# A change to a kernel

A Trainium2 kernel in raw Bass. Each change is traced through the code before it is run; then its result is given, and at the end why.

## The inputs

From the reference program:

~~~python
kernel_name = 'mk_gnn_resnorm_d2_gnn_r64_2f5480'
~~~

The reference program's inputs, by name, type and shape:

~~~text
x: float32 [50000, 128]
src: int32 [12500]
dst: int32 [12500]
edge_attr_128: float32 [12500, 128]
edge_type_8: int32 [12500]
L0_gnn_W_node: float32 [128, 128]
L0_gnn_b_node: float32 [128]
L0_gnn_W_edge: float32 [128, 128]
L0_gnn_b_edge: float32 [128]
L0_gnn_W_msg: float32 [128, 128]
L0_gnn_b_msg: float32 [128]
L1_gnn_W: float32 [2, 8, 128, 128]
L1_gnn_att_q: float32 [2, 128, 1]
L1_gnn_att_k: float32 [2, 128, 1]
L1_gnn_bias: float32 [2, 128]
~~~

## The kernel

This version passes the check below. Parts that the changes do not touch are left out, as marked.

~~~python
from contextlib import ExitStack
import concourse.bass as bass
from concourse import mybir
ALU = mybir.AluOpType
ACT = mybir.ActivationFunctionType
AX = mybir.AxisListType
F32 = mybir.dt.float32
BF16 = mybir.dt.bfloat16
I32 = mybir.dt.int32
U8 = mybir.dt.uint8
P = 128
EPS = 1e-5
SLOPE = 0.2
BIG = 1.0e30
SKIP = 1.0e6
G = 7
class Tally:
    def __init__(self, eng, sem):
        self.eng, self.sem, self.n = eng, sem, 0
    def of(self, ins):
        ins.then_inc(self.sem, 1)
        self.n += 1
        return ins
    def wait(self, n=None):
        self.eng.wait_ge(self.sem, self.n if n is None else n)
    def step(self, ins):
        self.of(ins)
        self.wait()
def graph_layers(nc, x, src, dst, ea, typ, w_node, b_node, w_edge, b_edge, w_msg, b_msg, w_rel, att_q,
                 att_k, bias, out):
    N, D = x.shape
    E = src.shape[0]
    R = w_rel.shape[1]
    TL = -(-E // P)
    NG = TL // G
    EP = P * TL
    QF, LAST = E // P, E % P
    GD = G * D
    HALVES = ((0, 512), (512, GD))
    SL = TL
    SC = SL // 2
    assert SL == 2 * SC
    FULL, REST = E // SL, E % SL
    assert D == P and TL % G == 0 and NG % 2 == 0 and QF == TL - 1 and 0 < LAST < P
    assert FULL == P - 1 and 0 < REST < SL
    BR = 10
    BC = N // P // BR
    BREM = N - BC * BR * P
    assert BREM <= P and (N // P) % BR == 0
    SLOTS = 3
    K_A = 3
    K_H = [K_A + NG, K_A + NG + 1 + 13]
    K_M = [K_H[0] + 1, K_H[1] + 2]
    K_E = [K_H[1], BC + 1]
    END = NG * (R - 1)
    TURN = [0] + [5 * g - 1 - max(0, g - NG + 3) for g in range(1, NG)]
    HA = 8
    N0 = (TURN[HA - 1] + 4, TURN[NG - 1] + 4)
    PIECES = 8
    STORE = [n + 2 * (PIECES - 1) for n in N0]
    SUMS = [STORE[0] + 5 + 4 * g for g in range(HA)]
    for g in range(HA, NG):
        SUMS.append(max(SUMS[-1] + 4, STORE[1] + 5, (g + 1) * (R - 1) + (4 if g < NG - 1 else 2)))
    SPARE = HA - 1
    SPREAD = [max(STORE[g >= HA], (g + 1) * (R - 1)) for g in range(NG - 1)]
    SPREAD.append(max(STORE[1], SUMS[SPARE]) + 1)
    REFILLS = [g for g in range(NG) if g != SPARE] + [SPARE]
    SLOTS_ALL = SUMS[-1] + 10
    CARRIES = ("keys", "turn", "turn", "max", None, "sum", "whole", None)
    W = 2 * BR + 2 * G
    XD, XS = 2 * BR, 2 * BR + G
    assert 0 < K_E[1] - K_M[1] < NG and SUMS[HA] > STORE[1] + 2
    x1_table = nc.dram_tensor("x1_table", (EP, D), F32).ap()
    h1_table = nc.dram_tensor("h1_table", (EP, D), F32).ap()
    typ_rows = nc.dram_tensor("typ_rows", (TL, P), U8).ap()
    same_rows = nc.dram_tensor("same_rows", (TL, P), U8).ap()
    alpha_rows = nc.dram_tensor("alpha_rows", (TL, P), F32).ap()
    with ExitStack() as ctx:
        def sb(name, shape, dt=F32):
            return ctx.enter_context(nc.sbuf_tensor(name, shape, dt))
        def sem(name):
            return ctx.enter_context(nc.semaphore(name))
        xs = sb("xs", [P, TL, D])
        ys = sb("ys", [P, TL, D])
        xd = sb("xd", [P, TL, D])
        work = sb("work", [P, 2, GD])
        stage = sb("stage", [P, SLOTS * BR * D])
        opT = sb("opT", [P, 2, GD])
        typB = sb("typB", [P, 2, GD], U8)
        sameB = sb("sameB", [P, 2, GD], U8)
        wr = sb("wr", [P, R, D])
        q8c = sb("q8c", [P, TL, R])
        q8r = sb("q8r", [TL, R, P])
        mixed = sb("mixed", [P, 2, P])
        identS = sb("identS", [P, P + 2])
        carryF = sb("carryF", [TL, TL])
        carryB = sb("carryB", [TL, TL])
        relu_row = sb("relu_row", [P, 2, P])
        turn = sb("turn", [P, P + 1])
        far = sb("far", [1, TL])
        hotE = sb("hot_edges", [P, TL, R], U8)
        wqk = sb("wqk", [P, 2, 2 * R])
        qk = sb("qk", [P, 2, 2])
        bcol = sb("bcol", [P, 8])
        first = sb("first", [P, 2])
        tail = sb("tail", [P, 1])
        skip = sb("skip", [P, 1])
# ... lines 108 to 111 left out
        outI = sb("outI", [P, TL], I32)
        posI = sb("posI", [P, TL], I32)
        src1 = sb("src1", [P, TL])
        rcpC = sb("rcpC", [P, TL])
# ... lines 116 to 124 left out
        ps_y = ctx.enter_context(nc.psum_tensor("ps_y", [P, 2, 1024], F32))
        ps_t = ctx.enter_context(nc.psum_tensor("ps_t", [P, 1024], F32))
        ps_k = ctx.enter_context(nc.psum_tensor("ps_k", [P, 512], F32))
        ps_s = ctx.enter_context(nc.psum_tensor("ps_s", [P, 512], F32))
# ... lines 129 to 137 left out
        def scr(n, width=1):
            return xd[:, S0 + n:S0 + n + width, :].rearrange("p a b -> p (a b)")
# ... lines 140 to 153 left out
        def slot(c):
            b = c % SLOTS
            return stage[:, b * BR * D:(b + 1) * BR * D].rearrange("p (r d) -> p r d", d=D)
        def grp(t, g):
            return t[:, g * G:g * G + G, :]
        def cols_of(t, g):
            return grp(t, g).rearrange("p a b -> p (a b)")
        def grpc(t, g):
            return t[:, g * G:g * G + G]
        def masked(n):
            return work[:, n % 3, :] if n % 3 < 2 else opT[:, 0, :]
        def alpha_home(g):
            return cols_of(xs, SPARE if g == NG - 1 else g)
        def back(t):
            return ps_s[:, t * P:(t + 1) * P] if t < 4 else ps_k[:, (t - 4) * P:(t - 3) * P]
        def wide(ap, n):
            return ap.unsqueeze(2).to_broadcast([ap.shape[0], ap.shape[1], n])
        def mid(ap, n):
            return ap.unsqueeze(1).to_broadcast([ap.shape[0], n, ap.shape[1]])
        src_in = sem("src_in"); idx_in = sem("idx_in"); par_in = sem("par_in"); w0_in = sem("w0_in"); w1_in = sem("w1_in")
        ea_in = [sem(f"ea_in{c}") for c in range(NG // 2)]
        flags_out = sem("flags_out"); srcB_in = sem("srcB_in")
        typB_in = [sem(f"typB_in{u}") for u in range(2)]
        sameB_in = [sem(f"sameB_in{u}") for u in range(2)]
        bulk_in = [sem(f"bulk_in{b}") for b in range(SLOTS)]
        bulk_out = [sem(f"bulk_out{b}") for b in range(SLOTS)]
        xs_in = [[sem(f"xs_in{j}{u}") for u in range(2)] for j in range(3)]
        xd_in = [sem(f"xd_in{u}") for u in range(2)]
        tab_out = [[sem(f"tab_out{j}{u}") for u in range(2)] for j in range(2)]
        rows_out = sem("rows_out")
        skips = sem("skips"); consts = sem("consts"); fills = sem("fills")
        src_f = sem("src_f"); src_T = sem("src_T"); src_r = sem("src_r"); flags_f = sem("flags_f")
        dst_f = sem("dst_f"); dst_T = sem("dst_T"); dst_r = sem("dst_r")
        diag_r = sem("diag_r"); diag_p = sem("diag_p"); deg_r = sem("deg_r"); deg_T = sem("deg_T")
        wmT_p = sem("wmT_p"); wmT_s = sem("wmT_s"); wrT_p = sem("wrT_p"); wrT_s = sem("wrT_s")
        bsum_r = sem("bsum_r"); mix_p = sem("mix_p"); mix_s = sem("mix_s"); c_r = sem("c_r")
        wqk_p = sem("wqk_p"); wqk_s = sem("wqk_s"); prol_d = sem("prol_d")
        pro = sem("dve_steps")
        b_sum = sem("b_sum"); b_sd = sem("b_sd"); b_rs = sem("b_rs"); b_norm1 = sem("b_norm1"); b_norm2 = sem("b_norm2")
        p_step = sem("p_step"); p_row = sem("p_row"); p_ready = sem("p_ready")
        a_T = sem("a_T"); a_Ts = sem("a_Ts"); a_msg = sem("a_msg"); a_ys = sem("a_ys"); a_scan = sem("a_scan")
        a_norm = sem("a_norm")
        x_T = sem("x_T"); x_used = sem("x_used")
        f_sum = sem("f_sum"); f_sd = sem("f_sd"); f_rs = sem("f_rs")
        f_rows = [sem(f"f_rows{j}") for j in range(3)]
        f_q = [sem(f"f_q{j}") for j in range(2)]; f_qs = [sem(f"f_qs{j}") for j in range(2)]
        q_T = sem("q_T"); q_used = sem("q_used")
        cy_in = sem("cy_in"); cy_ps = sem("cy_ps")
        w_diff = sem("w_diff")
        m_T = [sem(f"m_T{j}") for j in range(2)]; m_Ts = [sem(f"m_Ts{j}") for j in range(2)]
        m_mask = [sem(f"m_mask{j}") for j in range(2)]; m_used = [sem(f"m_used{j}") for j in range(2)]
        m_ys = [sem(f"m_ys{j}") for j in range(2)]
        k_s = [sem(f"k_s{j}") for j in range(2)]; k_c = [sem(f"k_c{j}") for j in range(2)]
        s_arg = [sem(f"s_arg{j}") for j in range(2)]; s_exp = [sem(f"s_exp{j}") for j in range(2)]
        s_alpha = [sem(f"s_alpha{j}") for j in range(2)]
        al_out = sem("al_out"); al_in = [sem(f"al_in{g}") for g in range(NG)]
        g_mul = [sem(f"g_mul{j}") for j in range(2)]
        g_scan = [sem(f"g_scan{j}") for j in range(2)]; g_act = [sem(f"g_act{j}") for j in range(2)]
        g_T = [sem(f"g_T{j}") for j in range(2)]; last_used = sem("last_used")
        refill = sem("refill")
        x_bulk = x[0:BC * BR * P].rearrange("(p r) d -> p r d", p=P)
        o_bulk = out[0:BC * BR * P].rearrange("(p r) d -> p r d", p=P)
        x1_rows = x1_table.rearrange("(t p) d -> p t d", p=P)
        h1_rows = h1_table.rearrange("(t p) d -> p t d", p=P)
        src_pad = src.unsqueeze(0)
        typ_flat = typ_rows.rearrange("t p -> (t p)").unsqueeze(0)
        same_flat = same_rows.rearrange("t p -> (t p)").unsqueeze(0)
        alpha_flat = alpha_rows.rearrange("t p -> (t p)").unsqueeze(0)
        Q16 = QF // 16 * 16
        BLOCKS = ((0, Q16), (Q16, QF))
        WHOLE = ((0, 112), (112, FULL))
        N_IDX = 4 + 3 + 3 + 3 + 3 + 2
        N_PAR = 15
        block = ctx.enter_context(nc.Block())
        @block.sync
        def _(sp):
            def load_rows(dest, v, s):
                for lo, hi in BLOCKS:
                    sp.dma_start(dest[lo:hi, :], v[lo * P:hi * P].rearrange("(t p) -> t p", p=P)).then_inc(s, 16)
                sp.dma_start(dest[QF:TL, 0:LAST], v[QF * P:E].unsqueeze(0)).then_inc(s, 16)
            def src_spread(g):
                if (g + 1) * GD <= E:
                    sp.dma_start(srcB, src_pad[:, g * GD:(g + 1) * GD].to_broadcast([P, GD])).then_inc(srcB_in, 16)
                    return
                real = E - g * GD
                sp.dma_start(srcB[:, 0:real], src_pad[:, g * GD:E].to_broadcast([P, real])).then_inc(srcB_in, 16)
                sp.dma_start(srcB[:, real:GD], src_pad[:, 0:GD - real].to_broadcast([P, GD - real])).then_inc(srcB_in, 16)
            def same_spread(n):
                g = n % NG
                sp.dma_start(sameB[:, n % 2, :], same_flat[:, g * GD:(g + 1) * GD].to_broadcast([P, GD])).then_inc(sameB_in[n % 2], 16)
            def typ_spread(n):
                g = n % NG
                sp.dma_start(typB[:, n % 2, :], typ_flat[:, g * GD:(g + 1) * GD].to_broadcast([P, GD])).then_inc(typB_in[n % 2], 16)
            def edges(c):
                t0_, t1_ = 2 * c * G, min(2 * (c + 1) * G, QF)
                sp.dma_start(ys[:, t0_:t1_, :], ea[t0_ * P:t1_ * P].rearrange("(t p) d -> p t d", p=P)).then_inc(ea_in[c], 16)
                if t1_ == QF:
                    sp.dma_start(ys[0:LAST, QF, :], ea[QF * P:E]).then_inc(ea_in[c], 16)
                    sp.dma_start(ys[LAST:P, QF, :], ea[0:P - LAST]).then_inc(ea_in[c], 16)
            def bulk_step(k):
                b = (k - 1) % SLOTS
                sp.wait_ge(b_norm2, k)
                sp.dma_start(o_bulk[:, (k - 1) * BR:k * BR, :], slot(b)).then_inc(bulk_out[b], 16)
                if k + SLOTS - 1 > BC:
                    return
                sp.wait_ge(bulk_out[b], 16 * ((k - 1) // SLOTS + 1))
                if k + SLOTS - 1 == BC:
                    sp.dma_start(slot(b)[0:BREM, 0, :], x[BC * BR * P:N]).then_inc(bulk_in[b], 16)
                    return
                c = k + SLOTS - 1
                sp.dma_start(slot(b), x_bulk[:, c * BR:(c + 1) * BR, :]).then_inc(bulk_in[b], 16)
            load_rows(srcR, src, src_in)
            sp.dma_start(srcR[QF:TL, LAST:P], src[0:P - LAST].unsqueeze(0)).then_inc(src_in, 16)
            src_spread(0)
            sp.wait_ge(fills, 5)
            load_rows(dstR, dst, idx_in)
            sp.dma_start(prevR[0:1, 1:P], dst[0:P - 1].unsqueeze(0)).then_inc(idx_in, 16)
            sp.dma_start(prevR[1:QF, :], dst[P - 1:QF * P - 1].rearrange("(t p) -> t p", p=P)).then_inc(idx_in, 16)
            sp.dma_start(prevR[QF:TL, 0:LAST], dst[QF * P - 1:E - 1].unsqueeze(0)).then_inc(idx_in, 16)
            for lo, hi in BLOCKS:
                sp.dma_start(nextR[lo:hi, :], dst[lo * P + 1:hi * P + 1].rearrange("(t p) -> t p", p=P)).then_inc(idx_in, 16)
            sp.dma_start(nextR[QF:TL, 0:LAST - 1], dst[QF * P + 1:E].unsqueeze(0)).then_inc(idx_in, 16)
            for lo, hi in WHOLE:
                sp.dma_start(dstS[lo:hi, :], dst[lo * SL:hi * SL].rearrange("(p t) -> p t", t=SL)).then_inc(idx_in, 16)
            sp.dma_start(dstS[FULL:P, 0:REST], dst[FULL * SL:E].unsqueeze(0)).then_inc(idx_in, 16)
            for lo, hi in WHOLE:
                sp.dma_start(aboveS[lo + 1:hi + 1, :], dst[lo * SL:hi * SL].rearrange("(p t) -> p t", t=SL)).then_inc(idx_in, 16)
            load_rows(typR, typ, idx_in)
            sp.dma_start(typR[QF:TL, LAST:P], typ[0:P - LAST].unsqueeze(0)).then_inc(idx_in, 16)
            edges(0)
            for c in range(2):
                sp.dma_start(slot(c), x_bulk[:, c * BR:(c + 1) * BR, :]).then_inc(bulk_in[c], 16)
            sp.wait_ge(flags_f, 1)
            sp.dma_start(typ_rows, typ8).then_inc(flags_out, 16)
            sp.dma_start(same_rows, same8).then_inc(flags_out, 16)
            sp.wait_ge(p_step, 1)
            src_spread(1)
            sp.wait_ge(flags_out, 32)
            same_spread(0)
            same_spread(1)
            for c in range(2, SLOTS):
                sp.dma_start(slot(c), x_bulk[:, c * BR:(c + 1) * BR, :]).then_inc(bulk_in[c], 16)
            for k in range(1, K_A):
                bulk_step(k)
            edges(1)
            typ_spread(0)
            typ_spread(1)
            for g in range(NG + 1):
                if 0 < g < NG - 1:
                    sp.wait_ge(p_step, g + 1)
                    src_spread(g + 1)
                if g % 2 and g // 2 + 2 < NG // 2:
                    edges(g // 2 + 2)
                if g < NG:
                    sp.wait_ge(a_scan, g + 1)
                    same_spread(g + 2)
                if g:
                    sp.wait_ge(f_rows[0], g)
                    sp.dma_start(grp(x1_rows, g - 1), grp(xd, g - 1)).then_inc(tab_out[0][(g - 1) % 2], 16)
                    bulk_step(K_A + g - 1)
                if g == NG - 1:
                    sp.wait_ge(p_ready, 1)
                    sp.dma_start(wr[:], w_rel[0].rearrange("r f g -> f r g")).then_inc(w0_in, 16)
            def alpha_store(j, half):
                sp.wait_ge(s_alpha[j], half + 1)
                if half:
                    for g in range(HA):
                        sp.wait_ge(al_in[g], 16 * (j + 1))
                    sp.dma_start(alpha_rows, lg).then_inc(al_out, 16)
                else:
                    sp.dma_start(alpha_rows[0:HA * G, :], lg[0:HA * G, :]).then_inc(al_out, 16)
                sp.wait_ge(al_out, 16 * (2 * j + half + 1))
            def alpha_spread(j, g):
                if g < NG - 1:
                    sp.wait_ge(m_used[j], (g + 1) * (R - 1))
                else:
                    sp.wait_ge(g_mul[j], SPARE + 1)
                sp.dma_start(alpha_home(g), alpha_flat[:, g * GD:(g + 1) * GD].to_broadcast([P, GD])).then_inc(al_in[g], 16)
            def sums_step(j, g):
                sp.wait_ge(g_scan[j], g + 1)
                n = (1 + j) * NG + g + 2
                if n < 3 * NG:
                    same_spread(n)
            def h1_store(g):
                sp.wait_ge(f_rows[1], g + 1)
                sp.dma_start(grp(h1_rows, g), grp(ys, g)).then_inc(tab_out[1][g % 2], 16)
            for j in range(2):
                for k in range(K_H[j], K_M[j] - 1):
                    bulk_step(k)
                for n in range(SLOTS_ALL):
                    g, r = n // (R - 1), n % (R - 1) + 1
                    if r == 4 and K_M[j] + g <= K_E[j]:
                        bulk_step(K_M[j] + g - 1)
                    if n in STORE:
                        alpha_store(j, STORE.index(n))
                    for s in range(NG):
                        if SPREAD[s] == n:
                            alpha_spread(j, s)
                        if SUMS[s] == n:
                            sums_step(j, s)
                        if j == 0 and SUMS[s] + 4 == n:
                            h1_store(s)
                    if g < NG and r == R - 1:
                        m = j * NG + g + 2
                        if m < 2 * NG:
                            sp.wait_ge(m_mask[j], (g + 1) * (R - 1))
                            typ_spread(m)
                        if j == 1 and K_M[j] + g == K_E[j]:
                            sp.wait_ge(b_norm2, BC + 1)
                            sp.dma_start(out[BC * BR * P:N], slot(BC)[0:BREM, 0, :]).then_inc(bulk_out[BC % SLOTS], 16)
                    if j == 0 and n == END:
                        sp.wait_ge(m_used[0], END)
                        sp.dma_start(wr[:], w_rel[1].rearrange("r f g -> f r g")).then_inc(w1_in, 16)
        @block.gpsimd
        def _(pool):
            nc.gpsimd.memset(dstR, N).then_inc(fills, 1)
            nc.gpsimd.memset(prevR, -1).then_inc(fills, 1)
            nc.gpsimd.memset(nextR, -1).then_inc(fills, 1)
            nc.gpsimd.memset(dstS, N).then_inc(fills, 1)
            nc.gpsimd.memset(aboveS, -1).then_inc(fills, 1)
            nc.gpsimd.memset(ones, 1.0).then_inc(consts, 1)
            nc.gpsimd.memset(epsc[:], EPS).then_inc(consts, 1)
            nc.gpsimd.memset(identS[:], 0.0).then_inc(consts, 1)
            nc.gpsimd.memset(turn[:], 0.0).then_inc(consts, 1)
            nc.gpsimd.memset(skip[:], 0.0).then_inc(consts, 1)
            pool.wait_ge(consts, 5)
            nc.gpsimd.affine_select(out=skip[:], in_=skip[:], compare_op=ALU.is_ge, fill=-BIG,
                                    base=HA * G - 1, pattern=[[0, 1]], channel_multiplier=-1).then_inc(skips, 1)
            nc.gpsimd.affine_select(out=identS[:], in_=identS[:], compare_op=ALU.not_equal, fill=1.0, base=1,
                                    pattern=[[-1, P + 2]], channel_multiplier=1).then_inc(consts, 1)
            def gather(g, buf, table, idx, sems, bound=None, first=None):
                u = g % 2
                if g >= 2:
                    pool.wait_ge(sems[u], 16 * G * (g // 2))
                for t in range(g * G, g * G + G):
                    if first is not None:
                        behind(g, first + t - g * G)
                    extra = {} if bound is None else dict(bounds_check=bound, oob_is_err=False)
                    nc.gpsimd.indirect_dma_start(
                        out=buf[:, t, :], out_offset=None, in_=table,
                        in_offset=bass.IndirectOffsetOnAxis(ap=idx[:, t:t + 1], axis=0), **extra).then_inc(sems[u], 16)
            def behind(g, n):
                i = g - 2
                if g == 0:
                    if n == G:
                        pool.wait_ge(mix_p, 1)
                    elif n == G + 1:
                        pool.wait_ge(cy_ps, 1)
                    elif n == G + 3:
                        pool.wait_ge(deg_T, 1)
                    elif n == G + 5:
                        pool.wait_ge(wqk_p, 1)
                elif g == 1:
                    if n < 2:
                        pool.wait_ge(a_T, n + 1)
                    elif n == G - 1:
                        pool.wait_ge(a_msg, 1)
                    elif n == G + 1:
                        pool.wait_ge(p_row, 1)
                elif i < 1:
                    return
                elif n == 0:
                    pool.wait_ge(a_T, 3 * i + 2)
                elif n == 2:
                    pool.wait_ge(x_T, i + 1)
                elif n == 4:
                    pool.wait_ge(a_T, 3 * i + 3)
                elif n == G + 3:
                    pool.wait_ge(a_msg, i + 2)
                elif n == G + 5:
                    pool.wait_ge(a_T, 3 * i + 4)
                elif n == 2 * G - 1:
                    pool.wait_ge(f_q[0], i)
            pool.wait_ge(src_r, 1)
            for g in range(NG):
                if g == 1:
                    pool.wait_ge(c_r, 1)
                elif g:
                    pool.wait_ge(a_scan, g - 1)
                gather(g, xs, x, srcI, xs_in[0], first=0)
                if g == 0:
                    pool.wait_ge(dst_r, 1)
                elif g == 1:
                    pool.wait_ge(a_ys, 1)
                if g * G + G > S0 and (g - 1) * G + G <= S0:
                    pool.wait_ge(prol_d, 1)
                    pool.wait_ge(flags_out, 32)
                    pool.wait_ge(mix_s, 2)
                    pool.wait_ge(wqk_s, 1)
                gather(g, xd, x, dstG, xd_in, first=G)
            for j in range(2):
                pool.wait_ge(p_ready, 1)
                for u in range(2):
                    pool.wait_ge(tab_out[j][u], 16 * NG // 2)
                for g in range(NG):
                    pool.wait_ge((a_norm, refill)[j], g + 1 if j == 0 else REFILLS.index(g) + 1)
                    gather(g, xs, (x1_table, h1_table)[j], posI, xs_in[j + 1], EP - 1)
            for b in range(SLOTS):
                pool.wait_ge(bulk_out[b], 16 * len(range(b, BC + 1, SLOTS)))
            for g in range(NG):
                pool.wait_ge(f_rows[2], g + 1)
                for t in range(g * G, g * G + G):
                    if g == NG - 1:
                        pool.wait_ge(f_rows[2], t - g * G + NG)
                    nc.gpsimd.indirect_dma_start(
                        out=out, out_offset=bass.IndirectOffsetOnAxis(ap=outI[:, t:t + 1], axis=0),
                        in_=xd[:, t, :], in_offset=None, bounds_check=N - 1, oob_is_err=False).then_inc(rows_out, 16)
            pool.wait_ge(rows_out, 16 * TL)
        @block.tensor
        def _(pe):
            identQ = ident[0:TL, 0:TL]
            pe.wait_ge(consts, 6)
            pe.wait_ge(src_f, 1)
            pe.transpose(ps_s[:, 0:TL], srcF, identQ).then_inc(src_T, 1)
            pe.wait_ge(dst_f, 1)
            pe.transpose(ps_t[:, 512:512 + TL], dstF, identQ)
            pe.transpose(ps_t[:, 512 + P:512 + P + TL], outF, identQ).then_inc(dst_T, 1)
            pe.wait_ge(diag_r, 1)
            pe.matmul(ps_k[0:TL, P:P + 2 * TL], ones[0:TL, 0:TL], diags, start=True, stop=True).then_inc(diag_p, 1)
            pe.wait_ge(par_in, 16 * N_PAR)
            pe.transpose(ps_t[:, 0:P], w_sm[:, 0, :], ident).then_inc(wmT_p, 1)
            for a in range(2 * R):
                mm = pe.transpose(ps_y[:, a // R, a % R * P:(a % R + 1) * P], w_all[:, a, :], ident)
            mm.then_inc(wrT_p, 1)
            pe.wait_ge(wmT_s, 1)
            pe.matmul(ps_t[:, P:2 * P], w_sm[:, 1, :], w_mT, start=True, stop=True)
            pe.matmul(ps_t[:, 2 * P:3 * P], w_sm[:, 2, :], w_mT, start=True, stop=True)
            pe.wait_ge(bsum_r, 1)
            pe.matmul(ps_t[:, 3 * P:3 * P + 1], w_mT, bcol[:, 2:3], start=True, stop=True).then_inc(mix_p, 1)
            uses = [0]
            def carry_product(mat, rhs, n):
                uses[0] += 1
                pe.wait_ge(cy_in, uses[0])
                pe.matmul(ps_s[0:TL, 0:n], mat[:], rhs, start=True, stop=True).then_inc(cy_ps, 1)
            def carry_turn():
                uses[0] += 1
                pe.wait_ge(cy_in, uses[0])
                pe.transpose(ps_s[:, 0:P], turn[:, 0:P], ident).then_inc(cy_ps, 1)
# ... lines 492 to 496 left out
            def turn_group(buf, g):
                pe.wait_ge(a_Ts, turned[0])
                for t in range(g * G, g * G + G):
                    mm = pe.transpose(ps_t[:, (t - g * G) * P:(t - g * G + 1) * P], buf[:, t, :], ident)
                mm.then_inc(a_T, 1)
                turned[0] += 1
            def query_scores(j, g, ready, n):
                pe.wait_ge(ready, n)
                if g:
                    pe.wait_ge(f_qs[j], g)
                for t in range(G):
                    mm = pe.matmul(ps_k[:, 3 * P + t * R:3 * P + (t + 1) * R], ys[:, g * G + t, :], wqk[:, 0, j * R:(j + 1) * R],
                                   start=True, stop=True)
                mm.then_inc(f_q[j], 1)
            def positions(g):
                pe.wait_ge(p_step, g + 1)
                for t in range(G):
                    o = ps_y[:, 1, t * P:t * P + SC + 1]
                    for u in range(2):
                        for w in range(2):
                            mm = pe.matmul(o, stepT[:, u, t * P:(t + 1) * P], colbf[:, w, u, :],
                                           start=(u == w == 0), stop=(u == w == 1))
                mm.then_inc(p_row, 1)
            def turn_xs(g):
                pe.wait_ge(xs_in[0][g % 2], (g // 2 + 1) * (16 * G))
                turn_group(xs, g)
            def messages(g):
                if g % 2 == 0:
                    pe.wait_ge(ea_in[g // 2], 16 if g < NG - 2 else 48)
                turn_group(ys, g)
                pe.wait_ge(a_Ts, turned[0])
                if g:
                    pe.wait_ge(a_ys, g)
                for lo, hi in HALVES:
                    pe.matmul(ps_y[:, 0, lo:hi], m_node, opT[:, 0, lo:hi], start=True, stop=False)
                    mm = pe.matmul(ps_y[:, 0, lo:hi], m_edge, opT[:, 1, lo:hi], start=False, stop=True)
                mm.then_inc(a_msg, 1)
# ... lines 534 to 536 left out
            def rows_scores(g):
                pe.wait_ge(f_rows[0], g + 1)
                turn_group(xd, g)
                pe.wait_ge(x_used, min(g + 2, NG))
                query_scores(0, g, a_Ts, turned[0])
            pe.wait_ge(wrT_s, 1)
# ... lines 543 to 570 left out
            def ps_t_free(*until):
                for s_, n in held[0]:
                    pe.wait_ge(s_, n)
                held[0] = until
            def layer(j):
                def turn_rows(g):
                    pe.wait_ge(xs_in[j + 1][g % 2], (g // 2 + 1) * (16 * G))
                    ps_t_free((m_Ts[j], g + 1))
                    for t in range(G):
                        mm = pe.transpose(ps_t[:, t * P:(t + 1) * P], xs[:, g * G + t, :], ident)
                    mm.then_inc(m_T[j], 1)
                def back_rows(g):
                    pe.wait_ge(g_act[j], g + 1)
                    if j == 0:
                        ps_t_free((f_rows[1], g + 1), (f_qs[1], g + 1))
                    else:
                        ps_t_free((last_used, g + 1))
                    for t in range(G):
# ... lines 589 to 594 left out
                def carry(p):
                    kind = CARRIES[p]
                    if kind == "keys":
                        uses[0] += 1
                        pe.wait_ge(cy_in, uses[0])
                        pe.transpose(ps_s[0:TL, 0:P], kcol, ident).then_inc(cy_ps, 1)
                    elif kind == "turn":
                        carry_turn()
                    elif kind == "max":
                        carry_product(carryB, mx[:, 0:1], 1)
                    elif kind == "sum":
                        carry_product(carryF, fm[:, P - 1:P], 1)
                    elif kind == "whole":
                        carry_product(carryB, rcp[:, 0:1], 1)
                def key_scores(g):
                    pe.wait_ge(m_Ts[j], g + 1)
                    if g:
                        pe.wait_ge(k_c[j], g)
                    for t in range(G):
                        mm = pe.matmul(ps_k[:, t * R:(t + 1) * R], xs[:, g * G + t, :], wqk[:, 1, j * R:(j + 1) * R],
                                       start=True, stop=True)
                    mm.then_inc(k_s[j], 1)
                def product(g, r, n):
                    u = g % 2
                    if r:
                        pe.wait_ge(m_mask[j], n + 1)
                    for lo, hi in HALVES:
                        rows = masked(n)[:, lo:hi] if r else cols_of(xs, g)[:, lo:hi]
                        mm = pe.matmul(ps_y[:, u, lo:hi], wr[:, r, :], rows, start=(r == 0), stop=(r == R - 1))
                    if r:
                        mm.then_inc(m_used[j], 1)
# ... lines 626 to 661 left out
        def _(act):
            a = nc.scalar
            def copy(o, i_):
                return a.activation(o, i_, ACT.Copy)
            def out_of_psum(o, i_, producer, n, done):
                act.wait_ge(producer, n)
                copy(o, i_).then_inc(done, 1)
            act.dma_start(w_sm[:, 0, :], w_msg).then_inc(par_in, 16)
            act.dma_start(w_sm[:, 1, :], w_node).then_inc(par_in, 16)
            act.dma_start(w_sm[:, 2, :], w_edge).then_inc(par_in, 16)
            act.dma_start(bcol[:, 0:1], b_node.unsqueeze(1)).then_inc(par_in, 16)
            act.dma_start(bcol[:, 1:2], b_edge.unsqueeze(1)).then_inc(par_in, 16)
            act.dma_start(bcol[:, 3:4], b_msg.unsqueeze(1)).then_inc(par_in, 16)
            for j in range(2):
                act.dma_start(bcol[:, 5 + j:6 + j], bias[j].unsqueeze(1)).then_inc(par_in, 16)
                act.dma_start(relu_row[:, j, :], bias[j:j + 1, :].to_broadcast([P, D])).then_inc(par_in, 16)
                act.dma_start(qk[:, j, 0:1], att_q[j]).then_inc(par_in, 16)
                act.dma_start(qk[:, j, 1:2], att_k[j]).then_inc(par_in, 16)
# ... lines 680 to 688 left out
            def root(k, lo, hi):
                h = k % 2
                return a.activation(sd[:, h, lo:hi], df[:, h, lo:hi], ACT.Sqrt, bias=epsc[:, 0:1], scale=1.0 / D)
            def bulk_norm(k, half, rows=range(BR)):
                h, c, done = k % 2, k - half, (b_norm1, b_norm2)[half]
                for r in rows:
                    n = half * BR + r
                    ins = a.activation(slot(c)[:, r, :], slot(c)[:, r, :], ACT.Identity,
                                       bias=nm[:, h, n:n + 1], scale=rs[:, h, n:n + 1])
                if rows[-1] == BR - 1:
                    ins.then_inc(done, 1)
            def bulk_step(k, first=True, second=True):
                act.wait_ge(b_sum, k + 1)
                root(k, 0 if first else BR, 2 * BR if second else BR).then_inc(b_sd, 1)
                act.wait_ge(b_rs, k + 1)
                if first:
                    bulk_norm(k, 0)
                if second:
                    bulk_norm(k, 1)
            def norm_rows(buf, g, h, o, done, each=False):
                for t in range(G):
                    ins = a.activation(buf[:, g * G + t, :], buf[:, g * G + t, :], ACT.Identity,
                                       bias=nm[:, h, o + t:o + t + 1], scale=rs[:, h, o + t:o + t + 1])
                    if each or t == G - 1:
                        ins.then_inc(done, 1)
            def query_scores_out(j, g):
                out_of_psum(grp(q8c, g), ps_k[:, 3 * P:3 * P + G * R].rearrange("p (t r) -> p t r", r=R), f_q[j], g + 1, f_qs[j])
            turned = [0]
            def turned_out(o):
                turned[0] += 1
                out_of_psum(o, ps_t[:, 0:GD], a_T, turned[0], a_Ts)
            def messages_out(g):
                act.wait_ge(a_msg, g + 1)
                a.activation(cols_of(ys, g), ps_y[:, 0, 0:GD], ACT.Identity, bias=bcol[:, 4:5]).then_inc(a_ys, 1)
# ... lines 723 to 766 left out
            for j in range(2):
                def rows_T(g):
                    out_of_psum(cols_of(xs, g), ps_t[:, 0:GD], m_T[j], g + 1, m_Ts[j])
                def keys_out(g):
                    out_of_psum(grp(k8c, g), ps_k[:, 0:G * R].rearrange("p (t r) -> p t r", r=R), k_s[j], g + 1, k_c[j])
                def products_out(g):
                    out_of_psum(cols_of(ys, g), ps_y[:, g % 2, 0:GD], m_used[j], (g + 1) * (R - 1), m_ys[j])
                for k in range(K_H[j], K_M[j] - 1):
                    bulk_step(k)
                def relu_sums(g):
                    act.wait_ge(g_scan[j], g + 1)
                    a.activation(cols_of(ys, g), cols_of(ys, g), ACT.Relu, bias=bcol[:, 5 + j:6 + j]).then_inc(g_act[j], 1)
                def fill(g):
                    copy(grp(xs, g), mid(relu_row[:, 0, :], G)).then_inc(refill, 1)
                def h1_out(g):
                    act.wait_ge(g_T[0], g + 1)
                    copy(cols_of(ys, g), ps_t[:, 0:GD]).then_inc(f_rows[1], 1)
                    copy(grp(q8c, g), ps_t[:, GD:GD + G * R].rearrange("p (t r) -> p t r", r=R)).then_inc(f_qs[1], 1)
                def last_norm(g):
                    act.wait_ge(f_sum, g + 1)
                    root(g, XD, XD + G).then_inc(f_sd, 1)
                    act.wait_ge(f_rs, g + 1)
                    norm_rows(xd, g, g % 2, XD, f_rows[2], each=g == NG - 1)
                k = K_M[j] - 1
                act.wait_ge(b_sum, k + 1)
                root(k, 0, 2 * BR).then_inc(b_sd, 1)
# ... lines 793 to 795 left out
                for n in range(SLOTS_ALL):
                    g, r = n // (R - 1), n % (R - 1) + 1
                    k = K_M[j] + g
                    if n == 0:
                        bulk_norm(k - 1, 0, range(BR // 2, BR))
                    if k <= K_E[j] and r in (2, 3):
                        bulk_norm(k - 1, 1, range((r - 2) * BR // 2, (r - 1) * BR // 2))
                    if k < K_E[j] and r == 4:
                        act.wait_ge(b_sum, k + 1)
                        root(k, 0, 2 * BR).then_inc(b_sd, 1)
                    if k < K_E[j] and r in (6, 7):
                        if r == 6:
                            act.wait_ge(b_rs, k + 1)
                        bulk_norm(k, 0, range((r - 6) * BR // 2, (r - 5) * BR // 2))
                    for s in range(NG):
                        if TURN[s] + 2 == n:
                            keys_out(s)
                        if s and TURN[s] == n:
                            rows_T(s)
                        if SUMS[s] == n:
                            relu_sums(s)
                        if j == 0 and SUMS[s] + 3 == n:
                            h1_out(s)
                            if s not in (SPARE, NG - 1):
                                fill(s)
                        if j == 1 and SUMS[s] + 6 == n:
                            last_norm(s)
                    for half in range(2):
                        if n == N0[half] + 8:
# ... lines 825 to 828 left out
                            ins.then_inc(s_exp[j], 1)
                    if j == 1 and r == R - 1 and k == K_E[j]:
                        bulk_step(BC + 1, first=False)
                    if n < END and r == R - 1:
                        products_out(g)
                if j == 0:
# ... lines 835 to 838 left out
        def _(dve):
            v = nc.vector
            T = Tally(dve, pro)
            STT, TT, TS = v.scalar_tensor_tensor, v.tensor_tensor, v.tensor_scalar
# ... lines 843 to 861 left out
            dve.sem_inc(src_r, 1)
            T.of(scan(pre[:], same[:], same[:], 1.0, ALU.mult, ALU.min))
            T.of(scan(suf[:, ::-1], nxt[:, ::-1], nxt[:, ::-1], 1.0, ALU.mult, ALU.min))
            dve.wait_ge(dst_T, 1)
            T.of(TS(dstG[:], ps_t[:, 512:512 + TL], float(N - 1), None, ALU.min))
            T.step(v.tensor_copy(outI[:], ps_t[:, 512 + P:512 + P + TL]))
            dve.sem_inc(dst_r, 1)
# ... lines 869 to 878 left out
            def spread_steps(g):
                dve.wait_ge(srcB_in, 16 * (g + 1 if g < NG - 1 else g + 2))
                T.of(TS(stepT[:, 0, :], srcB, first[:, 0:1], None, ALU.is_ge))
                T.wait()
                TS(stepT[:, 1, :], srcB, first[:, 1:2], None, ALU.is_ge).then_inc(p_step, 1)
# ... lines 884 to 895 left out
            def hand_over():
                uses[0] += 1
                dve.sem_inc(cy_in, 1)
            def take():
                dve.wait_ge(cy_ps, uses[0])
            def carried():
                hand_over()
                take()
            dve.wait_ge(par_in, 16 * N_PAR)
            T.of(TT(bcol[:, 2:3], bcol[:, 0:1], bcol[:, 1:2], ALU.add))
            T.step(TS(relu_row[:], relu_row[:], 0.0, None, ALU.max))
            dve.sem_inc(bsum_r, 1)
            carried()
            T.step(STT(t0[:], pre[:], ps_s[0:TL, 0:1], t0[:], ALU.mult, ALU.add))
# ... lines 910 to 918 left out
            def sums(k, lo, hi):
                stats, s2, d = (a[:, k % 2, lo:hi] for a in (st, sm, df))
                T.wait()
                T.of(TT(s2, stats[:, :, 1:3], stats[:, :, 4:6], ALU.add))
                T.step(TT(d, stats[:, :, 1], stats[:, :, 4], ALU.subtract))
                T.step(STT(d, d, 32.0, d, ALU.mult, ALU.mult))
                return TT(d, d, s2[:, :, 1], ALU.add)
            def scales(k, lo, hi):
                dev, s2, r_, n_ = (a[:, k % 2, lo:hi] for a in (sd, sm, rs, nm))
                T.step(v.reciprocal(r_, dev))
                return STT(n_, s2[:, :, 0], -0.5, r_, ALU.mult, ALU.mult)
            def bulk_first(k, rows=range(BR)):
                dve.wait_ge(bulk_in[k % SLOTS], 16 * (k // SLOTS + 1))
                for r in rows:
                    T.of(v.bn_stats(st[:, k % 2, r, :], slot(k)[:, r, :]))
            def bulk_shift(k):
                dve.wait_ge(b_norm1, k)
                T.of(TT(slot(k - 1), slot(k - 1), mid(relu_row[:, 1, :], BR), ALU.add))
            def bulk_second(k, rows=range(BR)):
                for r in rows:
                    if r == 0:
                        T.wait()
                    T.of(v.bn_stats(st[:, k % 2, BR + r, :], slot(k - 1)[:, r, :]))
            def bulk_sums(k, lo=0, hi=2 * BR):
                sums(k, lo, hi).then_inc(b_sum, 1)
            def bulk_scales(k, lo=0, hi=2 * BR):
                dve.wait_ge(b_sd, k + 1)
                scales(k, lo, hi).then_inc(b_rs, 1)
            def bulk_step(k, first=True, second=True):
                if first:
                    bulk_first(k)
                if second:
                    bulk_shift(k)
                    bulk_second(k)
                bulk_sums(k, 0 if first else BR, 2 * BR if second else BR)
                bulk_scales(k, 0 if first else BR, 2 * BR if second else BR)
            def bulk_piece(n, k):
                if 0 < n < 3:
                    bulk_first(k, range((n - 1) * BR // 2, n * BR // 2))
                elif n == 3:
                    bulk_shift(k)
                elif n == 4:
                    bulk_second(k)
                    bulk_sums(k)
                elif n == 6:
                    bulk_scales(k)
            def row_stats(buf, g, h, o):
                for t in range(G):
                    T.of(v.bn_stats(st[:, h, o + t, :], buf[:, g * G + t, :]))
            def search(g, between):
                dve.wait_ge(p_row, g + 1)
                rows = ps_y[:, 1, :].rearrange("p (t c) -> p t c", c=P)[:, 0:G, :]
                mine = wide(grpc(src1, g), SC)
                T.of(TS(grpc(mxC, g), rows[:, :, SC], float(SC), None, ALU.mult))
                for n, (op, o, red) in enumerate(((ALU.is_le, fmC, ALU.add), (ALU.is_equal, lgC, ALU.max))):
                    T.of(TT(hits, rows[:, :, 0:SC], mine, op))
                    found = T.n
                    between(2 * n)
                    T.wait(found)
                    T.of(v.tensor_reduce(grpc(o, g), hits, AX.X, red))
                    found = T.n
                    between(2 * n + 1)
                    T.wait(found)
            def running_sums(g, n, done):
                dve.wait_ge(sameB_in[n % 2], 16 * (n // 2 + 1))
                ins = scan(cols_of(ys, g), sameB[:, n % 2, :], cols_of(ys, g), tail[:, 0:1] if g else 0.0, ALU.mult, ALU.add)
                if g < NG - 1:
                    T.step(ins)
                    ins = v.tensor_copy(tail[:], ys[:, g * G + G - 1, P - 1:P])
                ins.then_inc(done, 1)
            bulk_step(0, second=False)
            for k in range(1, K_A):
                bulk_step(k)
            for g in range(NG):
# ... lines 993 to 996 left out
                running_sums(g, g, a_scan)
                row_stats(xs, g, h, XS)
                bulk_first(k)
                dve.wait_ge(x_T, g + 1)
# ... lines 1001 to 1006 left out
                row_stats(xd, g, h, XD)
                search(g, lambda n: bulk_shift(k) if n == 0 else bulk_second(k, range((n - 1) * 4, min(n * 4, BR))))
                sums(k, 0, W).then_inc(b_sum, 1)
                if g < NG - 1:
                    spread_steps(g + 1)
                else:
                    T.step(TT(fmC, fmC, mxC, ALU.add))
                    T.step(TS(lgC, lgC, -SKIP, SKIP - SC - 1.0, ALU.mult, ALU.add))
                    T.step(TT(lgC, lgC, fmC, ALU.add))
                    T.step(v.tensor_copy(posI[:], lgC))
                    dve.sem_inc(p_ready, 1)
                dve.wait_ge(b_sd, k + 1)
# ... lines 1019 to 1024 left out
            for j in range(2):
# ... lines 1026 to 1036 left out
                hand_over()
                for k in range(K_H[j] + 1, K_M[j]):
                    bulk_step(k)
                def own_queries():
                    take()
                    for r in range(R):
                        T.of(STT(q8r[:, r, :], suf[:], ps_s[0:TL, r:r + 1], q8r[:, r, :], ALU.mult, ALU.add))
                    T.wait()
                    T.step(TT(q8r[:], q8r[:], hot[:], ALU.mult))
                    T.step(v.tensor_reduce(qR[:], q8r[:].rearrange("p r e -> p e r"), AX.X, ALU.add))
                def chain(p, half):
                    if p == 0:
                        lo, hi = (HA, NG) if half else (0, HA)
                        own = slice(lo * G, hi * G)
                        if not half:
# ... lines 1052 to 1055 left out
                        hand_over()
                    elif p == 1:
                        take()
                        if half:
# ... lines 1060 to 1067 left out
                        hand_over()
                    elif p == 2:
                        take()
                        T.of(scan(turn[0:1, 1:TL + 1], far[0:1, :], ps_s[0:1, 0:TL], -BIG, ALU.add, ALU.max))
                        T.step(v.memset(turn[0:1, 0:1], -BIG))
                        hand_over()
                    elif p == 3:
                        take()
                        T.step(v.tensor_copy(mx[:, 0:1], ps_s[0:TL, 0:1]))
# ... lines 1077 to 1080 left out
                        hand_over()
                    elif p == 4:
                        take()
                        T.step(STT(mx, suf[:], ps_s[0:TL, 0:1], mx, ALU.mult, ALU.add))
                        if half:
                            T.of(TT(keep[:, 0:1], keep[:, 0:1], mx[:, P - 1:P], ALU.subtract))
                        else:
                            T.of(v.tensor_copy(keep[:, 0:1], mx[:, P - 1:P]))
                        T.step(TT(lg, lg, mx, ALU.subtract))
                        dve.sem_inc(s_arg[j], 1)
                    elif p == 5:
                        dve.wait_ge(s_exp[j], half + 1)
                        T.step(scan(fm, same[:], lg, 0.0, ALU.mult, ALU.add))
                        hand_over()
                    elif p == 6:
                        take()
                        T.step(STT(fm, pre[:], ps_s[0:TL, 0:1], fm, ALU.mult, ALU.add))
# ... lines 1098 to 1100 left out
                        hand_over()
                    elif p == 7:
                        take()
                        T.step(STT(rcp[:], suf[:], ps_s[0:TL, 0:1], rcp[:], ALU.mult, ALU.add))
# ... lines 1105 to 1110 left out
                def own_part():
                    T.step(TT(keep[:, 1:2], keep[:, 1:2], rcp[:, P - 1:P], ALU.mult))
                    T.step(TT(keep[:, 1:2], keep[:, 1:2], keep[:, 0:1], ALU.mult))
                    hand_over()
                def weighted(g):
                    if g == HA:
                        take()
                        T.step(TT(tail[:], tail[:], ps_s[:, 0:1], ALU.mult))
                    dve.wait_ge(m_ys[j], g + 1)
                    dve.wait_ge(al_in[g], 16 * (j + 1))
                    TT(cols_of(ys, g), alpha_home(g), cols_of(ys, g), ALU.mult).then_inc(g_mul[j], 1)
                    dve.wait_ge(g_mul[j], g + 1)
                    running_sums(g, (1 + j) * NG + g, g_scan[j])
                def last_rows(g):
                    dve.wait_ge(g_T[1], g + 1)
                    T.step(TT(cols_of(xd, g), ps_t[:, 0:GD], cols_of(xd, g), ALU.add))
                    dve.sem_inc(last_used, 1)
                    row_stats(xd, g, g % 2, XD)
                    sums(g, XD, XD + G).then_inc(f_sum, 1)
                def last_scales(g):
                    dve.wait_ge(f_sd, g + 1)
                    scales(g, XD, XD + G).then_inc(f_rs, 1)
                for n in range(SLOTS_ALL):
                    g, r = n // (R - 1), n % (R - 1) + 1
                    if n < END:
                        k = K_M[j] + g
                        m = j * NG + g
                        piece = bulk_piece if k < K_E[j] else lambda n, k: None
# ... lines 1139 to 1163 left out
_INS = ['x', 'src', 'dst', 'edge_attr_128', 'edge_type_8', 'L0_gnn_W_node', 'L0_gnn_b_node', 'L0_gnn_W_edge',
        'L0_gnn_b_edge', 'L0_gnn_W_msg', 'L0_gnn_b_msg', 'L1_gnn_W', 'L1_gnn_att_q', 'L1_gnn_att_k', 'L1_gnn_bias']
def kernel(**inputs):
# ... lines 1167 to 1171 left out
    for name in _INS:
        a = np.ascontiguousarray(inputs[name])
        arrays[f"in_{name}"] = a
        args.append(nc.dram_tensor(f"in_{name}", a.shape, mybir.dt.from_np(a.dtype), kind="ExternalInput").ap())
    args.append(nc.dram_tensor("out_0", inputs["x"].shape, F32, kind="ExternalOutput").ap())
# ... lines 1177 to 1180 left out
~~~

## The check

Each version is built for the chip and then run in the instruction-level simulator with its race detector on. The run must end, and the outputs must be finite and agree with the reference within bounds. A version can fail by a data race, a semaphore race, a deadlock, NaN or inf, wrong values, a read of memory that it has not written, or a refusal by the build. The simulator fills memory that was never written with NaN and refuses most reads of bytes that still belong to an earlier tile.

## Change 1, to the kernel above

~~~diff
--- before.py
+++ after.py
@@ -74,6 +74,7 @@
     h1_table = nc.dram_tensor("h1_table", (EP, D), F32).ap()
     typ_rows = nc.dram_tensor("typ_rows", (TL, P), U8).ap()
     same_rows = nc.dram_tensor("same_rows", (TL, P), U8).ap()
+    relu_rows = nc.dram_tensor("relu_rows", (BR, D), F32).ap()
     alpha_rows = nc.dram_tensor("alpha_rows", (TL, P), F32).ap()
     with ExitStack() as ctx:
         def sb(name, shape, dt=F32):
@@ -190,6 +191,7 @@
         wqk_p = sem("wqk_p"); wqk_s = sem("wqk_s"); prol_d = sem("prol_d")
         pro = sem("dve_steps")
         b_sum = sem("b_sum"); b_sd = sem("b_sd"); b_rs = sem("b_rs"); b_norm1 = sem("b_norm1"); b_norm2 = sem("b_norm2")
+        rows_r = sem("rows_r"); shift_in = sem("shift_in")
         p_step = sem("p_step"); p_row = sem("p_row"); p_ready = sem("p_ready")
         a_T = sem("a_T"); a_Ts = sem("a_Ts"); a_msg = sem("a_msg"); a_ys = sem("a_ys"); a_scan = sem("a_scan")
         a_norm = sem("a_norm")
@@ -218,6 +220,7 @@
         src_pad = src.unsqueeze(0)
         typ_flat = typ_rows.rearrange("t p -> (t p)").unsqueeze(0)
         same_flat = same_rows.rearrange("t p -> (t p)").unsqueeze(0)
+        relu_flat = relu_rows.rearrange("r d -> (r d)").unsqueeze(0)
         alpha_flat = alpha_rows.rearrange("t p -> (t p)").unsqueeze(0)
         Q16 = QF // 16 * 16
         BLOCKS = ((0, Q16), (Q16, QF))
@@ -296,6 +299,8 @@
             for k in range(1, K_A):
                 bulk_step(k)
             edges(1)
+            sp.wait_ge(bsum_r, 1)
+            sp.dma_start(relu_rows, relu_row[0:BR, 1, :]).then_inc(rows_r, 16)
             typ_spread(0)
             typ_spread(1)
             for g in range(NG + 1):
@@ -424,6 +429,11 @@
                     pool.wait_ge(a_T, 3 * i + 4)
                 elif n == 2 * G - 1:
                     pool.wait_ge(f_q[0], i)
+            def shift_rows(k):
+                pool.wait_ge(rows_r, 16)
+                pool.wait_ge(b_norm1, k)
+                b = (k - 1) % SLOTS
+                nc.gpsimd.dma_start(stage[:, b * BR * D:(b + 1) * BR * D], relu_flat.to_broadcast([P, BR * D]), accum_op=ALU.add).then_inc(shift_in, 16)
             pool.wait_ge(src_r, 1)
             for g in range(NG):
                 if g == 1:
@@ -445,9 +455,12 @@
                 pool.wait_ge(p_ready, 1)
                 for u in range(2):
                     pool.wait_ge(tab_out[j][u], 16 * NG // 2)
-                for g in range(NG):
-                    pool.wait_ge((a_norm, refill)[j], g + 1 if j == 0 else REFILLS.index(g) + 1)
-                    gather(g, xs, (x1_table, h1_table)[j], posI, xs_in[j + 1], EP - 1)
+                for g in range(NG + 2):
+                    if g < NG:
+                        pool.wait_ge((a_norm, refill)[j], g + 1 if j == 0 else REFILLS.index(g) + 1)
+                        gather(g, xs, (x1_table, h1_table)[j], posI, xs_in[j + 1], EP - 1)
+                    if g >= 2 and K_M[j] + g - 2 < K_E[j]:
+                        shift_rows(K_M[j] + g - 2)
             for b in range(SLOTS):
                 pool.wait_ge(bulk_out[b], 16 * len(range(b, BC + 1, SLOTS)))
             for g in range(NG):
@@ -955,9 +968,8 @@
             def bulk_piece(n, k):
                 if 0 < n < 3:
                     bulk_first(k, range((n - 1) * BR // 2, n * BR // 2))
-                elif n == 3:
-                    bulk_shift(k)
                 elif n == 4:
+                    dve.wait_ge(shift_in, 16 * (1 + sum(m < k for j in range(2) for m in range(K_M[j], K_E[j]))))
                     bulk_second(k)
                     bulk_sums(k)
                 elif n == 6:
~~~

### Trace

1. The diff, hunk by hunk.
 - New DRAM tensor `relu_rows` (BR, D) fp32.
 - New semaphores `rows_r`, `shift_in`.
 - New view `relu_flat`, shape (1, BR*D).
 - SP: after `edges(1)`, `wait_ge(bsum_r, 1)`, then a DMA of `relu_row[0:BR, 1, :]` to `relu_rows`, incrementing `rows_r` by 16.
 - Pool: new `shift_rows(k)`, waiting on `rows_r` and `b_norm1 >= k`, then an accumulating DMA into a `stage` slot, incrementing `shift_in`.
 - Pool layer loop: runs to NG + 2; gather(g) is followed by `shift_rows(K_M[j] + g - 2)` for g >= 2.
 - DVE `bulk_piece`: the n == 3 `bulk_shift(k)` goes; n == 4 waits on `shift_in`.

2. Sizes. ACT uses `r in (6, 7)` with r at most R-1, so R >= 8. `ps_y[:, a // R, a % R * P:...]` fits a 1024-wide half only if R <= 8. Hence R = 8 and R-1 = 7 slots per group. K_H = [NG+3, NG+17], K_M = [NG+4, NG+19], K_E[0] = NG+17, so layer 0 has 13 pieces. They run one per group with n < END, and the passing code needs all of them, so NG >= 13, and NG even gives 14 or more. `identQ = ident[0:TL, 0:TL]` keeps TL = 7·NG at 128 or below.

3. Source rows. `relu_row` is written by `T.step(TS(relu_row[:], ..., ALU.max))`, whose wait precedes `dve.sem_inc(bsum_r, 1)`. The SP read waits for that. The increment precedes `bulk_step(0)` on DVE, while SP has already waited on `b_norm2` in `bulk_step(1)` and `bulk_step(2)`, so the new SP wait is met on arrival. `rows_r` reaches 16 before any Pool read of `relu_rows`.

4. Legality and shapes. Destination `stage[:, b*1280:(b+1)*1280]` is [128, 1280]; the source broadcasts (1, 1280) to [128, 1280]. The (r d) order matches `slot`, each row being the same relu'd bias. The Trainium skill's DMA page ties accumulation during DMA to GpSimd, which issues it here, and no dtype cast occurs. Semaphores come to 120 plus one and a half per group (`ea_in` and `al_in`), out of the 256 on the core, of which some are reserved.

5. Does removing n == 3 lose an order? It took away `dve.wait_ge(b_norm1, k)` and a DVE write. Pool now holds the `b_norm1` wait, and DVE waits for `shift_in` before `bulk_second(k)`. For k = NG+4 the threshold is 16; for k = NG+16 it is 16·13; for k = NG+19 it is 16·14. ACT touches slot k-1 again only after `b_rs >= k+1`, which DVE increments after that wait. SP stores after `b_norm2`. The slot itself is ordered.

6. Can two accumulates mix on `shift_in`? Shift k+1 waits for `b_norm1 >= k+1`, raised by `bulk_norm(k, 0)`, which follows `b_rs >= k+1`, which follows DVE's wait for shift k. One is in flight at a time, so the shared count is sound.

7. Pool order is the next question: the shifts are now interleaved with the gathers in one instruction stream. For j = 0 the stream is gather 0, 1, 2, shift K_M, gather 3, shift K_M+1, gather 4, and so on. In general gather s follows shift K_M+s-3. Earlier, inside this loop, gathers waited only on `a_norm` (in layer 1 `refill`) and their own `xs_in` counts. Can a gather now be held behind an ACT event that itself needs that gather?

8. What releases shift K_M+s-3: `b_norm1 >= K_M+s-3`. `bulk_norm(0, 0)` makes the count 1, so that value comes from `bulk_norm(K_M+s-4, 0)`, and only its last half increments (`if rows[-1] == BR - 1`). ACT issues that half for k = K_M + g at r == 7, that is slot n = 7g + 6. With g = s-4, n = 7s - 22.

9. What needs gather s: PE `turn_rows(s)` waits for `xs_in[1][s % 2]`, then raises `m_T[0]`. ACT's `rows_T(s)` does `act.wait_ge(m_T[0], s+1)` at slot `TURN[s]` = 5s - 1 - max(0, s - NG + 3).

10. Trips by hand.
 - s = 3: shift K_M needs the norm of K_M-1, finished at slot 0; TURN[3] = 14. Fine.
 - s = 4: release at slot 6, need at slot 19. Fine.
 - s = 7: release at 27, need at 34. Fine.
 - s = 10: release at 48, need at 49. One slot to spare.
 - s = 11: release at 55, need at TURN[11] = 54, the correction being max(0, 14 - NG) = 0 for NG >= 14.
 The margin 2s - 21 in favour of the need has become negative.

11. Does slot order inside ACT rescue s = 11? Slot 54 is g = 7, r = 6. There ACT runs `bulk_norm(K_M+7, 0, range(0, 5))`, whose last row is 4, so no increment. Then the same slot's `for s in range(NG)` reaches `TURN[11] == 54` and calls `rows_T(11)`, waiting for `m_T[0] >= 12`. The increment of `b_norm1` to K_M+8 belongs to slot 55, r = 7, with k = K_M+7 = NG+11 < K_E[0] = NG+17, so that is where it is issued. ACT is one in-order stream and cannot pass slot 54.

12. The cycle closes. Pool, after gather 10, sits in `shift_rows(K_M+8)` on `b_norm1 >= K_M+8`. Gather 11 is therefore not issued. `xs_in[1][1]` stays at 5·112 = 560, while PE `turn_rows(11)` needs (11 // 2 + 1)·112 = 672. `m_T[0]` stays at 11. ACT waits for 12 at slot 54, and only its slot 55 can raise `b_norm1`. Nothing else printed increments `b_norm1`: its one printed producer is `bulk_norm`. PE's slot loop is left out, but any placement of `turn_rows(11)` still has to wait for gather 11.

13. Other places. In layer 1 the same interleaving recurs, but the run does not get there. The final Pool part waits on `bulk_out` after these loops and adds nothing new.

14. Weighing. The data, counts, shapes and slot ordering of the accumulate hold up. The Pool program order does not: from group 11 on, the gather lies behind a shift whose `b_norm1` value ACT produces after it needs that gather's transpose. This follows from program order on every schedule, and no earlier failure was found. The forecast is a hang in layer 0 involving Pool, PE and ACT, with DVE and SP stalling behind them.

Verdict before the run: it deadlocks (chance of passing: 4 in 100).

### Result

The version deadlocked.

~~~text
DeadlockException: Deadlock detected!
simulate(): machine quiescent with 19 timeline(s) still parked — deadlock:
  core 0 I-1562: parked on SemWait { wait: SyncWait { sync_type: semaphore, id: 166, ant_name: Some("b_norm1"), wait_mode: sem_ge_imm, wait_value: Some(26), wait_reg: None }, receive_overhead_ns: 8 }
  core 0 I-313: parked on SemWait { wait: SyncWait { sync_type: semaphore, id: 202, ant_name: Some("m_used0"), wait_mode: sem_ge_imm, wait_value: Some(56), wait_reg: None }, receive_overhead_ns: 0 }
  core 0 I-3920: parked on SemWait { wait: SyncWait { sync_type: semaphore, id: 127, ant_name: Some("xs_in11"), wait_mode: sem_ge_imm, wait_value: Some(672), wait_reg: None }, receive_overhead_ns: 12 }
  core 0 I-6153: parked on SemWait { wait: SyncWait { sync_type: semaphore, id: 196, ant_name: Some("m_T0"), wait_mode: sem_ge_imm, wait_value: Some(12), wait_reg: None }, receive_overhead_ns: 8 }
[cut]
~~~

## Trying a fix

Step 12 found this cycle. With NG = 14, Pool's wait for b_norm1 >= 26 is shift K_M[0]+8; PE waits for xs_in11 >= 672, ACT for m_T0 >= 12. Issuing every gather of a layer before its shifts cuts the cycle.

~~~diff
--- before.py
+++ after.py
@@ -456,10 +456,9 @@
                 for u in range(2):
                     pool.wait_ge(tab_out[j][u], 16 * NG // 2)
-                for g in range(NG + 2):
-                    if g < NG:
-                        pool.wait_ge((a_norm, refill)[j], g + 1 if j == 0 else REFILLS.index(g) + 1)
-                        gather(g, xs, (x1_table, h1_table)[j], posI, xs_in[j + 1], EP - 1)
-                    if g >= 2 and K_M[j] + g - 2 < K_E[j]:
-                        shift_rows(K_M[j] + g - 2)
+                for g in range(NG):
+                    pool.wait_ge((a_norm, refill)[j], g + 1 if j == 0 else REFILLS.index(g) + 1)
+                    gather(g, xs, (x1_table, h1_table)[j], posI, xs_in[j + 1], EP - 1)
+                for k in range(K_M[j], K_E[j]):
+                    shift_rows(k)
             for b in range(SLOTS):
                 pool.wait_ge(bulk_out[b], 16 * len(range(b, BC + 1, SLOTS)))
~~~

The gathers regain their old order and wait for no shift of their own layer; refill values come from ACT before layer 1's slots. Each shift then needs only b_norm1, which ACT raises before DVE needs that shift. The shift_in counts stay the same. The risks are an a_norm wait that rests on left-out lines, and a race the deadlock hid between the accumulate and stage accesses. Both look small. Chance of passing: 88 in 100.

The patched version passed the check.

The run confirms that the ring is gone; it was on the simulator, not on a chip. The patch cures the fault and keeps the accumulating DMA. It gives up the interleaving: in layer 0, shift K_M, which already stood behind gathers 0 to 2, now stands behind gathers 3 to 13 as well. "Each shift then needs only b_norm1" is false: `shift_rows` also waits for `rows_r`, whose DMA SP issues before the table stores that Pool has waited for, so this wait needs no shift and none of these gathers. That all refills come before layer 1's slots partly guesses at left-out lines. The loop serves both layers.

## Why change 1 failed

The deciding rule comes from the code: a wait in the Pool stream holds every later gather in it, so no such wait may need an ACT event that lies after ACT's own need for one of those gathers. In the kernel before the change the addition sat on DVE (`bulk_shift`), so no `b_norm1` wait stood before a gather.

A chip would hang too: the semaphore waits themselves are unsatisfiable by program order.

The trace in hindsight. Steps 7 to 12 decided it. One false formula: step 10, "The margin 2s - 21 in favour of the need has become negative". Need minus release is 5s - 1 - (7s - 22) = 21 - 2s, which is +1 at s = 10 and -1 at s = 11; 2s - 21 would be +1 there. The trips listed beside it are right.

Step 2 inferred NG >= 14 from the passing code's needs; the run settles NG = 14. Step 12 did not need PE's left-out slot loop: the printed wait in `turn_rows` was enough. The failing version's run did not reach the layer 1 recurrence of step 13; the patched version, whose loop is changed for both layers, ran to the end.

To carry over. When work that waits on another engine is threaded into an in-order stream of gathers, compare for each gather, not just the first few, the slot that releases the wait before it with the slot where the releasing engine itself needs that gather; two different rates (here 7 and 5 slots per group) cross late.
